# A change to a kernel

A Trainium2 kernel in raw Bass. Each change is traced through the code before it is run; then its result is given, and at the end why.

## The inputs

From the reference program:

~~~python
kernel_name = 'mk_seq_postln_d2_jaxref_r4_341c7e'
~~~

The reference program's inputs, by name, type and shape:

~~~text
L0_attn_x: float32 [4, 512, 512]
L0_attn_qk_w: float32 [512, 512]
L0_attn_vg_w: float32 [1024, 512]
L0_attn_o_w: float32 [512, 512]
L0_attn_a_w: float32 [16, 512]
L0_attn_b_w: float32 [16, 512]
L0_attn_b_bias: float32 [16]
L0_attn_beta_bias: float32 [16]
L0_attn_A_log: float32 [16]
L0_attn_dt_bias: float32 [16]
L0_attn_q_conv_w: float32 [256, 1, 4]
L0_attn_k_conv_w: float32 [256, 1, 4]
L0_attn_v_conv_w: float32 [512, 1, 4]
L0_ffn_gate_weight: float32 [8, 512]
L0_ffn_gate_up_weights: float32 [8, 704, 512]
L0_ffn_down_weights: float32 [8, 512, 352]
L0_ffn_shared_gate_up: float32 [1408, 512]
L0_ffn_shared_down: float32 [512, 704]
L1_attn_in_proj_w: float32 [2048, 512]
L1_attn_conv_w: float32 [1024, 4]
L1_attn_conv_b: float32 [1024]
L1_attn_x_proj_w: float32 [160, 1024]
L1_attn_dt_proj_w: float32 [1024, 128]
L1_attn_dt_proj_b: float32 [1024]
L1_attn_A_log: float32 [1024, 16]
L1_attn_D: float32 [1024]
L1_attn_out_proj_w: float32 [512, 1024]
L1_ffn_W_up: float32 [2048, 512]
L1_ffn_W_gate: float32 [2048, 512]
L1_ffn_W_down: float32 [512, 2048]
~~~

## The kernel

This version passes the check below. Parts that the changes do not touch are left out, as marked.

~~~python
from contextlib import ExitStack
import numpy as np
import concourse.bass as bass
from concourse import mybir
F32 = mybir.dt.float32
F32R = mybir.dt.float32r
BF16 = mybir.dt.bfloat16
U32 = mybir.dt.uint32
ALU = mybir.AluOpType
ACT = mybir.ActivationFunctionType
AX_X = mybir.AxisListType.X
ds = bass.ds
P = 128
B, T, D = 4, 512, 512
KT = D // P
NTOK = B * T
H, DK, DV = 16, 16, 32
CH = 16
NCH = T // CH
HG = 2
TL = HG * B
SCALE = DK ** -0.5
NQKV = 8
NPROJ = 12
E, FE = 8, 352
# ... lines 26 to 29 left out
BLK = 2 * P
NBLK = (2 * NTOK - E) // BLK + E
NH = 2 * NBLK
# ... lines 33 to 46 left out
    def link(self, ins):
        self.n += 1
        ins.then_inc(self.sem, 1)
        self.eng.wait_ge(self.sem, self.base + self.n)
def build(nc, a, out):
    ctx = ExitStack()
    with ctx:
# ... lines 54 to 94 left out
        KQ = view(0, 8192, "p (s l t) -> p s l t", s=2, l=TL)
        QT = view(8192, 4096, "p (l t) -> p l t", l=TL)
        LT = view(12288, 4096, "p (l t) -> p l t", l=TL)
        LTB = view(16384, 4096, "p (l t) -> p l t", l=TL)
        O = view(12288, 8192, "p (g h t) -> p g h t", g=HG, h=8)
        MT = view(20480, 4096, "p (l t) -> p l t", l=TL)
        AT = view(24576, 4096, "p (l t) -> p l t", l=TL)
        xin = view(20480, 8192, "p (k t) -> p k t", k=KT)
        V = view(28672, 8192, "p (l c v) -> p l c v", l=TL, c=NCH)
        V16 = view(28672, 8192, "p (g n v) -> p g n v", g=HG, n=B * NCH)
        wproj = view(28672, 6144, "p (c k m) -> p c k m", c=NPROJ, k=KT)
        vtok = view(28672 + 6144, 2048, "p (t c) -> p t c", t=KT)
        EX = 36864
        acc = view(EX, 1024, "p (s t) -> p s t", s=2)
        qks = view(EX + 1024, 2048, "p (c t) -> p c t", c=4)
        sq = view(EX + 3072, 2048, "p (c t) -> p c t", c=4)
        gst = view(EX + 5120, 2048, "p (c t) -> p c t", c=4)
        vst = view(EX + 7168, 2048, "p (c t) -> p c t", c=4)
        rows = view(EX + 9216, 1024, "p (s t) -> p s t", s=2)
# ... lines 114 to 122 left out
        tmpA = sb("tmpA", [P, 4, 512])
        dec = sb("dec", [P, 4, TL * NCH])
        bcol, nbg, gC, dcol = (dec[:, i].rearrange("p (l c) -> p l c", l=TL) for i in range(4))
        tA = tmpA[:].rearrange("p a t -> p (a t)")
        S = tA[:, 0:512].rearrange("p (s l v) -> p s l v", s=2, l=TL)
        R = tA[:, 512:1024].rearrange("p (s l v) -> p s l v", s=2, l=TL)
        Vn = tA[:, 1024:1536].rearrange("p (s l v) -> p s l v", s=2, l=TL)
        kst = tA[:, 1536:1792].rearrange("p (g m) -> p g m", g=HG)
# ... lines 131 to 137 left out
        selk = const(2 * 32).rearrange("p (c h) -> p c h", c=2)
        selkT = const(2 * P).rearrange("p (c m) -> p c m", c=2)
        bones = const(P)
        delta = const(T)
# ... lines 142 to 145 left out
        convw = const(NQKV * 4).rearrange("p (c j) -> p c j", c=NQKV)
        hp = const(4)
# ... lines 148 to 152 left out
        epsc = sb("epsc", [P, 4])
# ... lines 154 to 158 left out
        negA = sb("negA", [H, 1])
        bb = sb("bb", [48, 1])
        wab2 = sb("wab2", [P, KT, 48])
        psum = ctx.enter_context(nc.psum_tensor("psum", [P, 8, 512], F32))
        g_scr = scratch("g_scr", (B, P, 4 * T))
        v_tok = scratch("v_tok", (B, T, H * DV))
        w_exp = scratch("w_exp", (E, P, WGU))
        x_scr = scratch("x_scr", (NBLK * BLK, D))
        o_scr = scratch("o_scr", (NBLK * BLK, D))
        o_fm = scratch("o_fm", (B, H * DV, T))
        m_scr = scratch("m_scr", (P, TL * T))
        t_scr = scratch("t_scr", (P, TL * T))
        names = """consts xload wload conv_mm first_ok conv_ok qs_ok g_mm g_free g_out vt_out ab_mm gt_mm gt_a gt_d
        gt_row sq_ok nrm_mm std_ok rinv_ok bc_mm bc_used ab_used dch ach pch ini kx_ok g1_mm g_ev m_out
        m_in t_out t_in v_in pt_ok kx2_ok qx_ok tx_ok ax_ok kt_mm kdx_ok ks_mm r_ok tr_mm vn_ok st_mm
        s_ok o_mm o_ok osq_ok ostd_ok og_ok ms_mm kst_ok kst_mm xl_in on2 orv y_mm x_ok zr_out rl_out mk_ok sc_out gt_in0 gt_in1 ln_mean ln_c
# ... lines 175 to 187 left out
        for new, old, at in (
                ("xt_mm", "conv_mm", NQKV * B), ("xt_ok", "first_ok", NQKV * B), ("rk_mm", "gt_mm", B), ("sl_ok", "gt_row", B),
                ("rk_ini", "sq_ok", B), ("sh_mm", "nrm_mm", B), ("sx_ok", "std_ok", B), ("wh_ok", "rinv_ok", B),
                ("wl_ok", "bc_mm", 4 * B), ("bx_mm", "g_mm", 8 * B), ("bxh_ok", "ab_mm", 2 * B), ("bxl_ok", "gt_a", 2 * B),
                ("bg_mm", "gt_d", 2 * B), ("bu_mm", "qs_ok", NQKV * B), ("bs_ok", "kx_ok", NCH), ("ba_ok", "kx2_ok", NCH),
# ... lines 193 to 197 left out
                ("tg_in3", "o_out0", 16), ("td_in0", "o_out1", 16), ("td_in1", "o_out2", 16), ("oo_out0", "g_out", 64), ("oo_out1", "vt_out", 64)):
            renew(new, old, at)
        lnsq = tmpA[:]
# ... lines 201 to 227 left out
        both = view(46336, 128, "p (t e) -> p t e", t=NT)
# ... lines 229 to 233 left out
        jota = view(47008, NBLK)
        c_of, nb_of, cb_of, st_of, ones8 = (view(47032 + E * i, E) for i in range(5))
        eidf = view(47072, NBLK)
        slot_i = r_ix[:].rearrange("p t e -> p (t e)")
        eid_i = sb("eid_i", [P, NBLK], U32)
# ... lines 239 to 250 left out
        spe = tmpA[:].rearrange("p c t -> p (c t)")
# ... lines 252 to 283 left out
        def root_act(act, q):
            act.wait_ge(s["ln_var"], q + 1)
            nc.scalar.activation(lnstd, psum[:, 7], ACT.Sqrt, bias=epsc[:, 1:2]).then_inc(s["ln_std"], 1)
# ... lines 287 to 289 left out
        def center_dve(dve, q):
            v = nc.vector
            xb = x[:, :, (q % B) * T:(q % B + 1) * T]
            dve.wait_ge(s["ln_mean"], q + 1)
            v.tensor_tensor(xb, xb, psum[:, 7].unsqueeze(1).broadcast_to([P, KT, T]), ALU.subtract).then_inc(s["ln_c"], 1)
# ... lines 295 to 297 left out
        def root_inverse_dve(dve, q):
            dve.wait_ge(s["ln_std"], q + 1)
            nc.vector.reciprocal(lnrs, lnstd).then_inc(s["ln_c2"], 1)
        def apply_scale_dve(dve, q):
            xb = x[:, :, (q % B) * T:(q % B + 1) * T]
            dve.wait_ge(s["ln_c2"], q + 1)
            nc.vector.tensor_tensor(xb, xb, lnrs.unsqueeze(1).broadcast_to([P, KT, T]), ALU.mult).then_inc(s["ln_done"], 1)
# ... lines 305 to 307 left out
        def mean_pe(pe, q):
            mm = nc.tensor.matmul
            pe.wait_ge(s["x_ok"], q + 1)
            xb = x[:, :, (q % B) * T:(q % B + 1) * T]
            for k in range(KT):
                ins = mm(psum[:, 7], onesd[:], xb[:, k], start=(k == 0), stop=(k == KT - 1))
# ... lines 314 to 321 left out
        def prepare_sync(sp, part):
            if part < 3:
                for k in range(8 * part, min(8 * part + 8, NBLK)):
                    sp.dma_start(x_scr[BLK * k:BLK * k + BLK].rearrange("(p r) c -> p r c", p=P),
                                 LT[:, 3].unsqueeze(1).broadcast_to([P, 2, D])).then_inc(s["zr_out"], 16)
# ... lines 327 to 336 left out
        def moe_sync(sp):
            def shared(n):
                i, u, back = n % SC, n % 4, 4 if n < NA else 2
                if n in (NA, NA + 1):
                    wait(sp, "bd_mm", 2 * (NBLK - 1))
# ... lines 342 to 377 left out
            for k in range(NBLK):
                if k + 2 < NBLK:
# ... lines 380 to 385 left out
            store(NBLK - 1)
# ... lines 387 to 400 left out
        UN = 4 * NS
# ... lines 402 to 416 left out
        def scan_sync(sp):
# ... lines 418 to 429 left out
            def fill_bc(k):
                if k >= RING:
                    sp.wait_ge(s["hc_ok"], k - RING + 1)
                rows = bc_scr[k // UN].rearrange("(w n) t -> n w t", w=2)[unit(k % UN)[1]]
                sp.dma_start(BC[:, k % RING], rows.partition_broadcast(P)).then_inc(bc_in[k % RING][0], 16)
# ... lines 435 to 478 left out
        def route_consts_pool(pool):
# ... lines 480 to 487 left out
            g.iota(jota, [[1, NBLK]], base=0, channel_multiplier=0, allow_small_or_imprecise_dtypes=True).then_inc(s["rk_ini"], 1)
        def moe_pool(pool):
# ... lines 490 to 497 left out
            wait(pool, "oo_out0", 16 * ((NBLK + 1) // 2))
            wait(pool, "oo_out1", 16 * (NBLK // 2))
# ... lines 500 to 506 left out
            def add_rows(b):
                for t in range(4):
                    i = 4 * b + t
                    wait(pool, "cm_a", 2 * i + 2)
                    nc.gpsimd.tensor_tensor(ytk[:, t], ytk[:, t], G[b][:, t, 1], ALU.add).then_inc(s["cm_ok"], 1)
# ... lines 512 to 543 left out
        def route_exp(act, b):
            act.wait_ge(s["rt_d"], b + 1)
            nc.scalar.activation(r_e, r_e, ACT.Exp).then_inc(s["rt_a"], 1)
        def moe_act(act):
# ... lines 548 to 558 left out
            def round_x(b):
                if b == 2:
                    wait(act, "bd_mm", 2 * (NBLK - 1))
                if b == 3:
                    wait(act, "wl_ok", 4 * NBLK)
# ... lines 564 to 598 left out
            def scale_rows(i):
# ... lines 600 to 603 left out
                for w, o in ((0, ytk[:, t]), (1, G[b][:, t, 1])):
                    nc.scalar.activation(o, G[b][:, t, w], ACT.Identity, scale=wtop[:, w, i:i + 1]).then_inc(s["cm_a"], 1)
# ... lines 606 to 620 left out
            for h in range(NH):
# ... lines 622 to 625 left out
                if nx < NBLK:
# ... lines 627 to 631 left out
                if nx < NBLK:
# ... lines 633 to 649 left out
        def scan_act(act):
            act.sem_inc(s["dt_ok"], 2)
            ch = Chain(act, s["ach2"])
            ch.link(nc.scalar.activation(negA2[:], malog.rearrange("p c n -> p (c n)"), ACT.Exp))
            ch.link(nc.scalar.mul(negA2[:], negA2[:], -1.0))
            ch.link(nc.scalar.mul(dtb2[:], mamc[:, :, 5], 2.0))
            def first_tap(b, c):
# ... lines 657 to 661 left out
                nc.scalar.activation(cacc[:, c % 2], psum[:, 4 + c % 2], ACT.Identity, scale=mamc[:, c, 3:4],
                                     bias=mamc[:, c, 4:5]).then_inc(s["c_first"], 1)
# ... lines 664 to 676 left out
            def dt_in(b, c0):
                for c in (c0, c0 + 1):
# ... lines 679 to 681 left out
                    nc.scalar.activation(dt[:, b % 2, c], psum[:, 4 + c % 2], ACT.Identity, bias=dtb2[:, c:c + 1]).then_inc(s["dt_ok"], 1)
            def exp_half(b, h):
# ... lines 684 to 686 left out
                ch.link(nc.scalar.activation(spe, dt[:, b % 2, 4 * h:4 * h + 4].rearrange("p c t -> p (c t)"), ACT.Abs))
                nc.scalar.activation(spe, spe, ACT.Exp, scale=-1.0).then_inc(s["sp_a"], 1)
            def log_half(b, h):
                act.wait_ge(s["sp_d"], 2 * b + h + 1)
                nc.scalar.activation(spu, spu, ACT.Ln).then_inc(s["sp_a"], 1)
            def decays(b, i):
# ... lines 693 to 695 left out
                for t in range(2):
# ... lines 697 to 699 left out
                    nc.scalar.activation(psum[:, 2 + t], dt[:, b % 2, j + t], ACT.Exp, scale=negA2[:, at:at + 1]).then_inc(s["da_ok"], 1)
# ... lines 701 to 763 left out
        def weight_sums_act(act):
# ... lines 765 to 774 left out
            for j in range(12):
                act.wait_ge(s[f"ab_in{j % 3}"], 16 * (j // 3 + 1))
                nc.scalar.activation(absw[j % 3], absw[j % 3], ACT.Abs, accum_out=tsc[:, j:j + 1]).then_inc(s["ab_ok"], 1)
# ... lines 778 to 780 left out
        def ternary_act(act):
            act.sem_inc(s["t_s"], 1)
            act.sem_inc(s["t_up"], 1)
            def silu(n):
                act.wait_ge(s["t_act"], n + 1)
                act.wait_ge(s["t_g"], n + 1)
                nc.scalar.activation(ts[:, n % 2], psum[:, GT_BANK[n % 2]], ACT.Silu, scale=tsc[:, 15:16]).then_inc(s["t_s"], 1)
            def up(n):
                act.wait_ge(s["t_u"], n + 1)
                nc.scalar.activation(tu[:, n % 2], psum[:, 5], ACT.Identity, scale=tsc[:, 16:17]).then_inc(s["t_up"], 1)
# ... lines 791 to 825 left out
            for i in range(2):
                half = slice(256 * i, 256 * i + 256)
                act.wait_ge(s["ln_var"], q + 1 + i)
                nc.scalar.activation(lnstd[:, half], psum[:, 7 - i, 0:256], ACT.Sqrt, bias=epsc[:, 1:2]).then_inc(s["ln_std"], 1)
        def route_dve(dve, b, ch):
# ... lines 831 to 837 left out
            v.tensor_tensor(r_e, r_top, r_top[:, :, 0:1].broadcast_to([P, 4, E]), ALU.subtract).then_inc(s["rt_d"], 1)
# ... lines 839 to 842 left out
            v.tensor_tensor(both[:, tb], hot[:, 0, tb], hot[:, 1, tb], ALU.add).then_inc(s["mk_ok"], 1)
            dve.wait_ge(s["rt_a"], b + 1)
            ch.link(v.tensor_reduce(r_sum, r_e, AX_X, ALU.add))
            ch.link(v.reciprocal(wtop[:, 0, tb], r_sum))
            ch.link(v.tensor_tensor(wtop[:, 1, tb], r_e[:, :, 1], wtop[:, 0, tb], ALU.mult))
        def slots_dve(dve, ch):
# ... lines 849 to 857 left out
            ch.link(v.tensor_tensor_scan(cum.rearrange(flat), rmask.rearrange(flat), tot, 0.0, ALU.mult, ALU.add))
# ... lines 859 to 862 left out
            ch.link(v.tensor_reduce(nb_of, up, AX_X, ALU.add))
            ch.link(v.tensor_tensor_scan(cb_of, ones8, nb_of, 0.0, ALU.mult, ALU.add))
            ch.link(v.tensor_tensor(st_of, cb_of, nb_of, ALU.subtract))
            ch.link(v.tensor_tensor(cum, cum, tot_e, ALU.subtract))
            ch.link(v.scalar_tensor_tensor(out=cum, in0=st_of.unsqueeze(2).broadcast_to([P, E, NT]), scalar=float(BLK), in1=cum,
                                           op0=ALU.mult, op1=ALU.add))
            ch.link(v.tensor_tensor(tot_t, in_tile, cum.rearrange("p e t -> p t e"), ALU.add))
# ... lines 870 to 872 left out
            ch.link(v.tensor_reduce(slotf.rearrange("p (i t) -> p i t", i=2), own, AX_X, ALU.add))
            v.tensor_copy(slot_i, slotf).then_inc(s["sl_ok"], 1)
            past = rt[:, 0:NBLK * E].rearrange("p (j e) -> p j e", j=NBLK)
            ch.link(v.tensor_tensor(past, jota.unsqueeze(2).broadcast_to([P, NBLK, E]),
                                    cb_of.unsqueeze(1).broadcast_to([P, NBLK, E]), ALU.is_ge))
            ch.link(v.tensor_reduce(eidf, past, AX_X, ALU.add))
            ch.link(v.tensor_scalar(eidf, eidf, float(E - 1), None, ALU.min))
            v.tensor_copy(eid_i[:], eidf).then_inc(s["sl_ok"], 1)
        def residual_only(dve, q):
            xb = x[:, :, (q % B) * T:(q % B + 1) * T]
            dve.wait_ge(s["y_mm"], q + 1)
            nc.vector.tensor_tensor(xb, xb, psum[:, 0:4], ALU.add).then_inc(s["x_ok"], 1)
        def moe_dve(dve, ch):
            v = nc.vector
            def split_gu(n):
# ... lines 888 to 893 left out
                v.tensor_tensor(gul[pair(n)], gu[slot(n)], guh[pair(n)].bitcast(F32), ALU.subtract).then_inc(s["f_gs"], 1)
            def split_dn(n):
# ... lines 896 to 901 left out
                v.tensor_tensor(dnl[pair(n)], dn[slot(n)], dnh[pair(n)].bitcast(F32), ALU.subtract).then_inc(s["f_ds"], 1)
# ... lines 903 to 908 left out
            def rest(n):
# ... lines 910 to 912 left out
                v.tensor_tensor(hal[pair(n)], ha[pair(n)], hah[pair(n)].bitcast(F32), ALU.subtract).then_inc(s["f_hl"], 1)
            def rest_x(b):
                dve.wait_ge(s["xh_ok"], b + 1)
                v.tensor_tensor(xl[b], x[:, :, b * T:(b + 1) * T], xh[b].bitcast(F32), ALU.subtract).then_inc(s["xl_ok"], 1)
            def add_shared(b):
                xb = x[:, :, b * T:(b + 1) * T]
# ... lines 919 to 921 left out
                v.tensor_tensor(xb, xb, psum[:, 0:4], ALU.add).then_inc(s["sx_ok" if b < B - 1 else "x_ok"], 1)
            def lo(k, j):
# ... lines 924 to 926 left out
                v.tensor_tensor(wlo[u][0:p, c0:c1], wraw[u][0:p, c0:c1], whi[u][0:p, c0:c1].bitcast(F32),
                                ALU.subtract).then_inc(s["wl_ok"], 1)
            def tokens_lo(h):
# ... lines 930 to 932 left out
                v.tensor_tensor(xbl[:, h % 2].rearrange("p k t -> p (k t)"), psum[:, 6],
                                xbh[:, h % 2].rearrange("p k t -> p (k t)").bitcast(F32), ALU.subtract).then_inc(s["bxl_ok"], 1)
            def act_lo(h):
# ... lines 936 to 938 left out
                v.tensor_tensor(atl[:, h % 2], psum[:, 7, 0:384], ath[:, h % 2].bitcast(F32), ALU.subtract).then_inc(s["bal_ok"], 1)
# ... lines 940 to 945 left out
            def add_routed(i):
# ... lines 947 to 952 left out
                v.tensor_tensor(xt, xt, psum[:, 6].rearrange("p (k m) -> p k m", k=KT), ALU.add).then_inc(s["x_ok"] if last else s["cx_ok"], 1)
# ... lines 954 to 973 left out
            for h in range(NH):
# ... lines 975 to 980 left out
                if nx < NBLK:
# ... lines 982 to 1008 left out
        def residual_dve(dve, q):
            xb = x[:, :, (q % B) * T:(q % B + 1) * T]
            dve.wait_ge(s["y_mm"], q + 1)
            nc.vector.tensor_tensor(xb, xb, psum[:, 0:4], ALU.add).then_inc(s["x_ok"], 1)
            dve.wait_ge(s["x_ok"], q + 1)
            ln_dve(dve, q)
        def residual_tile(dve, b, m):
            xb = x[:, m, b * T:(b + 1) * T]
# ... lines 1017 to 1021 left out
            nc.vector.tensor_tensor(xb, xb, psum[:, bank], ALU.add).then_inc(s["res_ok" if m < 3 else "x_ok"], 1)
        def scan_dve(dve):
# ... lines 1024 to 1027 left out
            def conv(b, c):
                dve.wait_ge(s["c_first"], NDT * b + c + 1)
                o, ps = cacc[:, c % 2], psum[:, 4 + c % 2]
                for j in (1, 2, 3):
                    ins = v.scalar_tensor_tensor(out=o[:, j:], in0=ps[:, 0:T - j], scalar=mamc[:, c, 3 - j:4 - j],
                                                 in1=o[:, j:], op0=ALU.mult, op1=ALU.add)
# ... lines 1034 to 1036 left out
            def log1p_parts(b, h):
                dve.wait_ge(s["sp_a"], 4 * b + 2 * h + 1)
                ch.link(v.tensor_scalar(spu, spe, 1.0, None, ALU.add))
                v.scalar_tensor_tensor(out=spe, in0=spu, scalar=-1.0, in1=spe, op0=ALU.add, op1=ALU.subtract).then_inc(s["sp_d"], 1)
            def softplus(b, h):
# ... lines 1042 to 1044 left out
                ch.link(v.tensor_tensor(spu, spu, spe, ALU.subtract))
                v.scalar_tensor_tensor(out=d, in0=d, scalar=0.0, in1=spu, op0=ALU.max, op1=ALU.add).then_inc(s["sp_f"], 1)
# ... lines 1047 to 1051 left out
            def scan(b, i):
                k = UN * b + i
                dve.wait_ge(s["db_ok"], k + 1)
                for t in range(2):
                    dve.wait_ge(s["da_ok"], 2 * k + t + 1)
                    v.tensor_tensor_scan(dB[:, k % 4, t], psum[:, 2 + t], dB[:, k % 4, t], 0.0, ALU.mult, ALU.add).then_inc(s["sc"], 1)
# ... lines 1058 to 1064 left out
            def gate(b, c):
                xc, yc = xs[:, b % 2, c], dt[:, b % 2, c]
                dve.wait_ge(s["ys_ok"], NDT * b + c + 1)
                v.scalar_tensor_tensor(out=yc, in0=xc, scalar=mamd[:, c:c + 1], in1=yc, op0=ALU.mult,
                                       op1=ALU.add).then_inc(s["y_ok"], 1)
# ... lines 1070 to 1117 left out
        def scales_dve(dve, ch):
# ... lines 1119 to 1121 left out
            ch.link(v.tensor_reduce(mean, psum[:, 7, 0:12].rearrange("p (w h) -> p w h", h=4), AX_X, ALU.add))
            ch.link(v.tensor_scalar(mean, mean, D / (F1 * D), EPS_T, ALU.mult, ALU.add))
# ... lines 1124 to 1126 left out
        def ternary_dve(dve):
            v = nc.vector
            ch = Chain(dve, s["dch3"])
            def quantise(w, h):
# ... lines 1131 to 1137 left out
                v.scalar_tensor_tensor(out=q, in0=m, scalar=tsc[:, 21 + w:22 + w], in1=tg, op0=ALU.is_lt, op1=ALU.subtract
# ... lines 1139 to 1142 left out
            def rest(n):
                u = n % 4
                dve.wait_ge(s["th_ok"], n + 1)
                v.tensor_tensor(tal[u], ta[:, u % 2], tah[u].bitcast(F32), ALU.subtract).then_inc(s["tl_ok"], 1)
            def rest_x(b, i):
                k = slice(2 * i, 2 * i + 2)
                dve.wait_ge(s["xh_ok"], B + 2 * b + i + 1)
                v.tensor_tensor(txl[:, k], x[:, k, b * T:(b + 1) * T], txh[:, k].bitcast(F32), ALU.subtract).then_inc(s["xl_ok"], 1)
            def residual(b):
                q = 3 * B + b
                xb = x[:, :, b * T:(b + 1) * T]
                dve.wait_ge(s["y_mm"], q + 1)
                v.scalar_tensor_tensor(out=xb, in0=psum[:, 0:4], scalar=tsc[:, 17:18], in1=xb, op0=ALU.mult,
                                       op1=ALU.add).then_inc(s["x_ok"], 1)
# ... lines 1157 to 1192 left out
            for m in range(KT):
                xb = x[:, m, q % B * T:q % B * T + T]
                dve.wait_ge(s["y_mm"], 4 * B + m)
                v.scalar_tensor_tensor(out=xb, in0=psum[:, m], scalar=tsc[:, 17:18], in1=xb, op0=ALU.mult,
                                       op1=ALU.add).then_inc(s["x_ok"], 1)
            for i in range(2):
                xb = x[:, :, q % B * T + 256 * i:q % B * T + 256 * i + 256]
                dve.wait_ge(s["ln_mean"], q + 1 + i)
                v.tensor_tensor(xb, xb, psum[:, 7 - i, 0:256].unsqueeze(1).broadcast_to([P, KT, 256]), ALU.subtract).then_inc(s["ln_c"], 1)
            for i in range(2):
                xb, half = x[:, :, q % B * T + 256 * i:q % B * T + 256 * i + 256], slice(256 * i, 256 * i + 256)
                dve.wait_ge(s["ln_std"], q + 1 + i)
                v.reciprocal(lnrs[:, half], lnstd[:, half]).then_inc(s["ln_c2"], 1)
                dve.wait_ge(s["ln_c2"], q + 1 + i)
                v.tensor_tensor(xb, xb, lnrs[:, half].unsqueeze(1).broadcast_to([P, KT, 256]), ALU.mult).then_inc(s["ln_done"], 1)
# ... lines 1208 to 1603 left out
        def _(sp):
# ... lines 1605 to 1607 left out
            for b in range(B):
                sp.dma_start(xin[:, :, b * T:(b + 1) * T], a["x"][:, :, b * T:(b + 1) * T]).then_inc(s["xload"], 16)
            sp.wait_ge(s["ini"], 5)
            for b in range(B):
                prepare_sync(sp, b)
                sp.wait_ge(s["g_free"], 2 + 8 * b + 4)
                sp.dma_start(g_scr[b], gst.rearrange("p c t -> p (c t)")).then_inc(s["g_out"], 16)
# ... lines 1615 to 1617 left out
            for hg in range(HG):
                for h in range(8):
                    c = (hg * 8 + h) * DV
                    sp.dma_start(V16[16 * h:16 * h + 16, hg],
# ... lines 1622 to 1646 left out
        def _(pool):
            ch = Chain(pool, s["pch"])
            nc.gpsimd.memset(epsc[:, 0:1], EPS_L2).then_inc(s["ini"], 1)
            nc.gpsimd.memset(epsc[:, 1:2], EPS_LN).then_inc(s["ini"], 1)
            nc.gpsimd.memset(epsc[:, 2:3], EPS_RMS).then_inc(s["ini"], 1)
            nc.gpsimd.memset(onesd[:], 1.0 / D).then_inc(s["ini"], 1)
            nc.gpsimd.memset(LT[:, 3], 0.0).then_inc(s["ini"], 1)
            nc.gpsimd.memset(wab2[:, :, 16:32], 0.0).then_inc(s["ini"], 1)
            pool.wait_ge(s["consts"], 16)
            for w in range(2):
                nc.gpsimd.tensor_copy(wab2[:, :, 32 * w:32 * w + H], wab[:, :, H * w:H * w + H]).then_inc(s["ini"], 1)
            pool.wait_ge(s["bc_used"], 4 + 4 * B)
            pool.wait_ge(s["qs_ok"], NQKV * B)
            pool.wait_ge(s["g_out"], 16 * B)
            pool.wait_ge(s["vt_out"], 16 * B)
            def expand(dst, src, i, done):
                nc.gpsimd.tensor_tensor(dst.rearrange("p l (h j) -> p l h j", h=8),
                                        src[:, :, ds(i * CH, CH)].unsqueeze(2).broadcast_to([P, TL, 8, CH]),
                                        bmask.unsqueeze(1).unsqueeze(3).broadcast_to([P, TL, 8, CH]),
                                        ALU.mult).then_inc(done, 1)
            with pool.Fori(0, NCH // 2) as half:
                for u in range(2):
                    c = 2 * half
                    pool.wait_ge(s["g1_mm"], c + u + 1)
                    expand(KX[:, u], KQ[:, 0], c + u, s["kx_ok"])
            pool.wait_ge(s["g1_mm"], 2 + NCH)
            pool.wait_ge(s["ab_ok"], 12)
            with pool.Fori(0, NCH // 2) as half:
                for u in range(2):
                    c = 2 * half
                    pool.wait_ge(s["kt_mm"], c + u + 1)
                    pool.wait_ge(s["r_ok"], c + u + 2)
                    expand(KX[:, u], KQ[:, 0], c + u, s["kx2_ok"])
                    pool.wait_ge(s["o_mm"], c + u + 1)
                    expand(QX[:, u], QT, c + u, s["qx_ok"])
            for b in range(B):
                u = b % 2
                pool.wait_ge(s[f"ol_in{u}"], 32 * (b // 2 + 1))
                if b == 1:
                    route_consts_pool(pool)
                nc.gpsimd.tensor_tensor(gl[:, u], gl[:, u], ot[:, u], ALU.mult).then_inc(s["og_ok"], 1)
            moe_pool(pool)
            scan_pool(pool)
            ternary_pool(pool)
        @block.scalar
        def _(act):
            ch = Chain(act, s["ach"])
            act.wait_ge(s["ini"], 4)
            act.sem_inc(s["o_ok"], 2)
            act.wait_ge(s["consts"], 16)
            act.sem_inc(s["g_free"], 2)
# ... lines 1698 to 1705 stand in the diff
                        if c >= 2 or b:
                            act.wait_ge(s["qs_ok"], NQKV * b + c - 1)
                        nc.scalar.activation(acc[:, c % 2], psum[:, 4 + c % 4], ACT.Identity,
                                             scale=convw[:, c, 3:4]).then_inc(s["first_ok"], 1)
                    if c:
                        if c == 1 and b:
                            act.wait_ge(s["bc_used"], 4 + 4 * b)
                        act.wait_ge(s["conv_ok"], 2 + NQKV * b + c)
                        dst = qks[:, c - 1] if c <= 4 else vst[:, c - 5]
# ... lines 1715 to 1741 stand in the diff
                if b:
                    act.wait_ge(s["vt_out"], 16 * b)
                for i in range(4):
                    act.wait_ge(s["g_mm"], 8 * b + 4 + i + 1)
                    nc.scalar.copy(vtok[:, :, i * P:(i + 1) * P],
                                   psum[:, 4 + i].rearrange("p (t c) -> p t c", t=4)).then_inc(s["g_free"], 1)
            weight_sums_act(act)
            with act.Fori(0, NCH // 2) as half:
                for u in range(2):
                    c = 2 * half
                    act.wait_ge(s["ks_mm"], c + u + 1)
                    nc.scalar.copy(kst, psum[:, u, 0:HG * P].rearrange("p (g m) -> p g m", g=HG)).then_inc(s["kst_ok"], 1)
                    act.wait_ge(s["tr_mm"], c + u + 1)
                    nc.scalar.copy(Vn[:, u], psum[:, 6, 256:512].rearrange("p (l v) -> p l v", l=TL)).then_inc(s["vn_ok"], 1)
                    act.wait_ge(s["o_mm"], 2 + c + u + 1)
                    nc.scalar.copy(O[:, :, :, ds((c + u) * CH, CH)],
                                   psum[:, 2:4, 0:P].rearrange("p g (h i) -> p g h i", h=8)).then_inc(s["o_ok"], 1)
            def o_square(b):
                act.wait_ge(s[f"ol_in{b % 2}"], 32 * (b // 2 + 1))
                if b:
                    act.wait_ge(s["ms_mm"], 4 * b)
                nc.scalar.activation(osq, ot[:, b % 2], ACT.Square).then_inc(s["osq_ok"], 1)
            def o_root(b):
                if b:
                    act.wait_ge(s["on2"], 4 * b)
                for j in range(4):
                    act.wait_ge(s["ms_mm"], 4 * b + j + 1)
                    nc.scalar.activation(ostd[:, j], psum[:, 4 + j % 2], ACT.Sqrt, bias=epsc[:, 2:3]).then_inc(s["ostd_ok"], 1)
            o_square(0)
            o_root(0)
            for b in range(B):
                if b + 1 < B:
                    o_square(b + 1)
                    o_root(b + 1)
                if b:
                    route_exp(act, b - 1)
                square_act(act, b)
                root_act(act, b)
            route_exp(act, B - 1)
            moe_act(act)
            scan_act(act)
            ternary_act(act)
        @block.vector
# ... lines 1785 to 1791 stand in the diff
            dve.sem_inc(s["bc_used"], 4)
            dve.sem_inc(s["ab_used"], 2)
# ... lines 1794 to 1801 stand in the diff
                    for j in (1, 2, 3):
                        ins = v.scalar_tensor_tensor(out=o[:, j:], in0=ps[:, 0:T - j], scalar=convw[:, c, 3 - j:4 - j],
                                                     in1=o[:, j:], op0=ALU.mult, op1=ALU.add)
# ... lines 1805 to 1853 stand in the diff
                    c = 2 * half
                    dve.wait_ge(s["g1_mm"], 2 + c + u + 1)
                    g = psum[:, u, 0:256].rearrange("p (l i) -> p l i", l=TL)
                    v.tensor_tensor(MT[:, :, ds((c + u) * CH, CH)], g[:, :, 0:CH], LTB[:, :, ds((c + u) * CH, CH)], ALU.mult)
                    v.tensor_tensor(AT[:, :, ds((c + u) * CH, CH)], g[:, :, CH:2 * CH], LT[:, :, ds((c + u) * CH, CH)],
                                    ALU.mult).then_inc(s["g_ev"], 1)
            dve.wait_ge(s["v_in"], 256)
            ch.link(v.tensor_tensor(V, V, bcol.unsqueeze(3).broadcast_to([P, TL, NCH, DV]), ALU.mult))
            dve.wait_ge(s["g_out"], 16 * B)
            dve.wait_ge(s["vt_out"], 16 * B)
            ch.link(v.tensor_copy(PT, dl16.unsqueeze(2).broadcast_to([P, CH, 2 * TL, CH])))
            dve.wait_ge(s["m_in"], 256)
            for i in range(1, CH):
                t = ptmp[:, 0:2 * TL * i * i].rearrange("p (l j m) -> p l j m", l=2 * TL, j=i)
                ch.link(v.tensor_tensor(t, PT[:, 0:i, :, 0:i].rearrange("p j l m -> p l j m"),
                                        PM[:, 0:i, :, i].rearrange("p m l -> p l m").unsqueeze(2).broadcast_to([P, 2 * TL, i, i]),
                                        ALU.mult))
                ch.link(v.tensor_reduce(PT[:, 0:i, :, i].rearrange("p j l -> p l j"), t, AX_X, ALU.add, negate=True))
            dve.sem_inc(s["pt_ok"], 1)
            dve.wait_ge(s["t_in"], 16)
            dve.wait_ge(s["ab_ok"], 12)
            def expand(dst, src, i, done):
                v.tensor_tensor(dst.rearrange("p l (h j) -> p l h j", h=8),
                                src[:, :, ds(i * CH, CH)].unsqueeze(2).broadcast_to([P, TL, 8, CH]),
                                bmask.unsqueeze(1).unsqueeze(3).broadcast_to([P, TL, 8, CH]), ALU.mult).then_inc(done, 1)
            v.memset(S[:, 0], 0.0).then_inc(s["s_ok"], 1)
            with dve.Fori(0, NCH // 2) as half:
                for u in range(2):
                    c = 2 * half
                    i = c + u
                    dve.wait_ge(s["s_ok"], i + 1)
                    v.tensor_tensor(S[:, 1 - u], S[:, u], gC[:, :, ds(i, 1)].broadcast_to([P, TL, DV]), ALU.mult).then_inc(s["dvx"], 1)
# ... lines 1886 to 1891 left out
                    v.tensor_tensor(R[:, u], R[:, u], V[:, :, ds(i, 1), :].rearrange("p l o v -> p l (o v)"), ALU.add).then_inc(s["r_ok"], 1)
# ... lines 1893 to 1898 left out
                    v.tensor_tensor(S[:, 1 - u], S[:, 1 - u], psum[:, 7, 0:256].rearrange("p (l v) -> p l v", l=TL),
                                    ALU.add).then_inc(s["s_ok"], 1)
            def gated(b):
                dve.wait_ge(s["og_ok"], b + 1)
                for j in range(4):
                    dve.wait_ge(s["ostd_ok"], 4 * b + j + 1)
                    v.reciprocal(ostd[:, j], ostd[:, j]).then_inc(s["orv"], 1)
                    dve.wait_ge(s["orv"], 4 * b + j + 1)
                    v.tensor_tensor(ot[:, b % 2, j], ostd[:, j], gl[:, b % 2, j], ALU.mult).then_inc(s["on2"], 1)
            scales_dve(dve, ch)
            gated(0)
            for b in range(B):
                if b + 1 < B:
                    gated(b + 1)
                if b == 0:
                    dve.wait_ge(s["xl_in"], 32)
                residual_only(dve, b)
                if b:
                    route_dve(dve, b - 1, ch)
                center_dve(dve, b)
                scale_dve(dve, b)
            route_dve(dve, B - 1, ch)
            moe_dve(dve, ch)
            scan_dve(dve)
            ternary_dve(dve)
        @block.tensor
        def _(pe):
            mm = nc.tensor.matmul
            pe.wait_ge(s["consts"], 16)
            pe.wait_ge(s["wload"], 48)
            pe.sem_inc(s["g1_mm"], 2)
            pe.sem_inc(s["o_mm"], 2)
            pe.sem_inc(s["kt_mm"], 2)
            pe.sem_inc(s["cw_used"], 2)
            pe.sem_inc(s["red_mm"], 4)
            pe.sem_inc(s["t_dn"], 4)
            for b in range(B):
                pe.wait_ge(s["xload"], 64)
                xb = xin[:, :, b * T:(b + 1) * T]
                def proj(c, bank, done):
# ... lines 1939 to 1951 stand in the diff
                    elif j >= 4:
                        pe.wait_ge(s["conv_ok"], 2 + NQKV * b + j - 4 + 1)
                    elif b:
                        pe.wait_ge(s["g_free"], 2 + 8 * b - 4 + j + 1)
                def gate_tile(i):
                    ring_wait(NQKV + i)
                    proj(NQKV + i, 4 + i, s["g_mm"])
                def values_t(i):
                    ring_wait(NQKV + 4 + i)
                    pe.wait_ge(s["qs_ok"], NQKV * b + 4 + i + 1)
                    for t in range(KT):
                        ins = nc.tensor.transpose(psum[:, 4 + i, t * P:(t + 1) * P], vst[:, i, t * P:(t + 1) * P], ident)
                    ins.then_inc(s["g_mm"], 1)
                def inverse_norms(i):
# ... lines 1966 to 2005 stand in the diff
                    c = 2 * half
                    pe.wait_ge(s["kx_ok"], c + u + 1)
                    pe.wait_ge(s["g_ev"], c + u + 1)
                    for l in range(TL):
                        if l in (2, 4, 6):
                            pace(2, 1)
                        ins = mm(psum[:, u, l * 32:(l + 1) * 32], KX[:, u, l], KQ[:, :, l, ds((c + u) * CH, CH)], start=True, stop=True)
                    ins.then_inc(s["g1_mm"], 1)
            with pe.Fori(0, NCH // 2) as half:
                for u in range(2):
                    c = 2 * half
                    i = c + u
                    pe.wait_ge(s["kx2_ok"], i + 1)
                    pe.wait_ge(s["s_ok"], i + 1)
                    for l in range(TL):
                        q = DV * (l % B)
                        ins = mm(psum[q:q + DV, u, l // B * P:(l // B + 1) * P], S[:, u, l], KX[:, u, l], start=True, stop=True)
                    ins.then_inc(s["ks_mm"], 1)
                    def keys_t(ls):
                        for l in ls:
                            ins = nc.tensor.transpose(psum[:, 4 + l // 4, (l % 4) * P:(l % 4 + 1) * P], KX[:, u, l], ident)
                        return ins
                    pe.wait_ge(s["kdx_ok"], i + 1)
                    keys_t(range(4))
                    pe.wait_ge(s["kst_ok"], i + 1)
                    for g in range(HG):
                        ins = nc.tensor.transpose(psum[:, 6, g * P:(g + 1) * P], kst[:, g], ident)
                    ins.then_inc(s["kst_mm"], 1)
                    keys_t(range(4, TL)).then_inc(s["kt_mm"], 1)
                    pace(u, 3)
                    pe.wait_ge(s["r_ok"], 2 + i + 1)
# ... lines 2037 to 2088 left out
def kernel(**inp):
# ... lines 2090 to 2102 left out
    selk = np.zeros((P, 2, 32), f)
    selkT = np.zeros((P, 2, P), f)
    for c in range(2):
        for h in range(8):
            selk[16 * h:16 * h + 16, c, 8 * c + h] = 1
            for r in (0, 32):
                selkT[r + 8 * c + h, c, 16 * h:16 * h + 16] = 1
    delta = (p[:, None] % CH == tok[None] % CH).astype(f)
# ... lines 2111 to 2116 left out
    convw = conv.reshape(NQKV, P, 4).transpose(1, 0, 2)
    hp = np.zeros((P, 4), f)
    for i, n in enumerate(("L0_attn_dt_bias", "L0_attn_b_bias", "L0_attn_beta_bias", "L0_attn_A_log")):
        hp[:H, i] = g[n]
# ... lines 2121 to 2124 left out
    cst = np.concatenate([flat(np.ascontiguousarray(v)) for v in (
        np.eye(P, dtype=f), selk, selkT, bones, delta, smask, bmask, dl16, iota8, convw, hp,
# ... lines 2127 to 2146 left out
    def gate_up(gt, upw, n):
        t = np.stack([gt.reshape(n, P, KT, P), upw.reshape(n, P, KT, P)])
# ... lines 2149 to 2176 left out
~~~

## The check

Each version is built for the chip and then run in the instruction-level simulator with its race detector on. The run must end, and the outputs must be finite and agree with the reference within bounds. A version can fail by a data race, a semaphore race, a deadlock, NaN or inf, wrong values, a read of memory that it has not written, or a refusal by the build. The simulator fills memory that was never written with NaN and refuses most reads of bytes that still belong to an earlier tile.

## Change 1, to the kernel above

~~~diff
--- before.py
+++ after.py
@@ -1698,8 +1698,20 @@
             ch.link(nc.scalar.activation(small[0:H, 0:1], hp[0:H, 3:4], ACT.Exp))
             ch.link(nc.scalar.mul(negA[:], small[0:H, 0:1], -1.0))
             ch.link(nc.scalar.activation(bb[32:48], hp[0:H, 1:2], ACT.Identity, bias=hp[0:H, 2:3]))
-            gt = [gst[0:H, i] for i in range(4)]
+            gt = [sq[0:H, i] for i in range(4)]
             for b in range(B):
+                act.wait_ge(s["gt_mm"], b + 1)
+                if b:
+                    act.wait_ge(s["nrm_mm"], b)
+                    act.wait_ge(s["ab_mm"], 2 * b)
+                ch.link(nc.scalar.activation(rows[32:48, 1], psum[32:48, 0], ACT.Sigmoid, bias=bb[32:48]))
+                ch.link(nc.scalar.activation(gt[0], psum[0:H, 0], ACT.Identity, bias=hp[0:H, 0:1]))
+                ch.link(nc.scalar.activation(gt[1], gt[0], ACT.Abs))
+                nc.scalar.activation(gt[1], gt[1], ACT.Exp, scale=-1.0).then_inc(s["gt_a"], 1)
+                act.wait_ge(s["gt_d"], 2 * b + 1)
+                nc.scalar.activation(gt[3], gt[2], ACT.Ln).then_inc(s["gt_a"], 1)
+                act.wait_ge(s["gt_d"], 2 * b + 2)
+                nc.scalar.activation(rows[0:H, 0], gt[0], ACT.Exp, scale=negA[:]).then_inc(s["gt_row"], 1)
                 for c in range(NQKV + 1):
                     if c < NQKV:
                         act.wait_ge(s["conv_mm"], NQKV * b + c + 1)
@@ -1715,27 +1727,14 @@
                         nc.scalar.activation(dst, acc[:, (c - 1) % 2], ACT.Silu).then_inc(s["qs_ok"], 1)
                     if c == 4:
                         act.wait_ge(s["qs_ok"], NQKV * b + 4)
+                        act.wait_ge(s["gt_row"], b + 1)
                         nc.scalar.activation(sq, qks, ACT.Square).then_inc(s["sq_ok"], 1)
-                        act.wait_ge(s["gt_mm"], b + 1)
-                        if b:
-                            act.wait_ge(s["g_out"], 16 * b)
-                            act.wait_ge(s["ab_mm"], 2 * b)
-                        ch.link(nc.scalar.activation(rows[32:48, 1], psum[32:48, 2], ACT.Sigmoid, bias=bb[32:48]))
-                        ch.link(nc.scalar.activation(gt[0], psum[0:H, 2], ACT.Identity, bias=hp[0:H, 0:1]))
-                        ch.link(nc.scalar.activation(gt[1], gt[0], ACT.Abs))
-                        nc.scalar.activation(gt[1], gt[1], ACT.Exp, scale=-1.0).then_inc(s["gt_a"], 1)
-                    if c == 5:
-                        act.wait_ge(s["gt_d"], 2 * b + 1)
-                        nc.scalar.activation(gt[3], gt[2], ACT.Ln).then_inc(s["gt_a"], 1)
-                    if c == 6:
+                    if c == 7:
                         act.wait_ge(s["nrm_mm"], b + 1)
-                        if b:
-                            act.wait_ge(s["ab_used"], 2 + 2 * b)
-                        nc.scalar.activation(tmpA[0:64, 3], psum[0:64, 0], ACT.Sqrt, bias=epsc[0:64, 0:1]).then_inc(s["std_ok"], 1)
-                    if c == 7:
-                        act.wait_ge(s["gt_d"], 2 * b + 2)
-                        nc.scalar.activation(rows[0:H, 0], gt[0], ACT.Exp, scale=negA[:]).then_inc(s["gt_row"], 1)
-                act.wait_ge(s["gt_row"], b + 1)
+                        act.wait_ge(s["ab_used"], 2 + 2 * (b + 1))
+                        nc.scalar.activation(tmpA[0:64, 0], psum[0:64, 2], ACT.Sqrt, bias=epsc[0:64, 0:1]).then_inc(s["std_ok"], 1)
+                if b:
+                    act.wait_ge(s["g_out"], 16 * b)
                 for i in range(4):
                     act.wait_ge(s["g_mm"], 8 * b + i + 1)
                     nc.scalar.activation(gst[:, i], psum[:, 4 + i], ACT.Silu).then_inc(s["g_free"], 1)
@@ -1785,7 +1784,7 @@
         def _(dve):
             ch = Chain(dve, s["dch"])
             v = nc.vector
-            gt = [gst[0:H, i] for i in range(4)]
+            gt = [sq[0:H, i] for i in range(4)]
             dve.wait_ge(s["consts"], 16)
             dve.sem_inc(s["conv_ok"], 2)
             dve.sem_inc(s["tl_ok"], 2)
@@ -1794,8 +1793,9 @@
             dve.sem_inc(s["g_ev"], 2)
             dve.sem_inc(s["kdx_ok"], 1)
             dve.sem_inc(s["r_ok"], 2)
+            c3 = "p (c i) -> p c i"
             for b in range(B):
-                for c in range(NQKV):
+                def conv_tile(c):
                     dve.wait_ge(s["first_ok"], NQKV * b + c + 1)
                     o = acc[:, c % 2]
                     ps = psum[:, 4 + c % 4]
@@ -1805,49 +1805,60 @@
                         if j < 3:
                             ch.link(ins)
                     ins.then_inc(s["conv_ok"], 1)
-                    if c == 5:
-                        dve.wait_ge(s["gt_a"], 2 * b + 1)
-                        v.tensor_scalar(gt[2], gt[1], 1.0, None, ALU.add).then_inc(s["gt_d"], 1)
-                        dve.wait_ge(s["gt_d"], 2 * b + 1)
-                        ch.link(v.scalar_tensor_tensor(out=gt[1], in0=gt[2], scalar=-1.0, in1=gt[1], op0=ALU.add, op1=ALU.subtract))
-                        ch.link(v.tensor_scalar(rows[32:48, 1], rows[32:48, 1], 2.0, None, ALU.mult))
-                    if c == 6:
-                        dve.wait_ge(s["gt_a"], 2 * b + 2)
-                        ch.link(v.tensor_tensor(gt[3], gt[3], gt[1], ALU.subtract))
-                        v.scalar_tensor_tensor(out=gt[0], in0=gt[0], scalar=0.0, in1=gt[3], op0=ALU.max,
-                                               op1=ALU.add).then_inc(s["gt_d"], 1)
-                    if c == 7:
-                        dve.wait_ge(s["std_ok"], b + 1)
-                        v.reciprocal(tmpA[0:64, 2], tmpA[0:64, 3]).then_inc(s["rinv_ok"], 1)
-                for i in range(4):
-                    dve.wait_ge(s["bc_mm"], 4 * b + i + 1)
-                    dst = KQ[:, 1 - i // 2, (i % 2) * B + b]
-                    v.scalar_tensor_tensor(out=dst, in0=qks[:, i], scalar=SCALE if i < 2 else 1.0,
-                                           in1=psum[:, (i + 1) % 2], op0=ALU.mult, op1=ALU.mult).then_inc(s["bc_used"], 1)
-                dve.wait_ge(s["bc_used"], 4 + 4 * (b + 1))
-                if b == 3:
-                    dve.wait_ge(s["zr_out"], 16 * NBLK)
-                for hg in range(HG):
-                    l = hg * B + b
+                def decay_scans(hg):
+                    l, pa = hg * B + b, psum[:, 2 - 2 * hg]
+                    a0, a1, gm = tmpA[:, 0], tmpA[:, 1], tmpA[:, 2 + hg]
+                    if b == 3 and hg == 0:
+                        dve.wait_ge(s["zr_out"], 16 * NBLK)
                     dve.wait_ge(s["ab_mm"], 2 * b + hg + 1)
-                    pa, pb = psum[:, 2], psum[:, 3]
-                    a0, a1, gm, t3 = (tmpA[:, i] for i in range(4))
                     ch.link(v.tensor_tensor(a0, pa, smask, ALU.mult))
                     ch.link(v.tensor_tensor(a1, pa, a0, ALU.subtract))
                     ch.link(v.tensor_tensor_scan(LT[:, l], a0, delta, 0.0, ALU.mult, ALU.add))
                     ch.link(v.tensor_tensor_scan(gm, a0, a1, 0.0, ALU.mult, ALU.add))
-                    ch.link(v.tensor_tensor(QT[:, l], KQ[:, 1, l], gm, ALU.mult))
+                    ch.link(v.tensor_tensor(LTB[:, l], LT[:, l], delta, ALU.subtract))
+                def decay_columns(hg):
+                    l, pb = hg * B + b, psum[:, 3 - 2 * hg]
+                    t3, gm = tmpA[:, 1], tmpA[:, 2 + hg]
                     ch.link(v.tensor_tensor(t3, gm, delta, ALU.mult))
-                    c3 = "p (c i) -> p c i"
                     ch.link(v.tensor_reduce(nbg[:, l], t3.rearrange(c3, i=CH), AX_X, ALU.add))
                     ch.link(v.tensor_tensor(t3, pb, delta, ALU.mult))
                     ch.link(v.tensor_reduce(bcol[:, l], t3.rearrange(c3, i=CH), AX_X, ALU.add))
                     ch.link(v.scalar_tensor_tensor(out=nbg[:, l], in0=nbg[:, l], scalar=-1.0, in1=bcol[:, l],
                                                    op0=ALU.mult, op1=ALU.mult))
-                    ch.link(v.tensor_tensor(LTB[:, l], LT[:, l], delta, ALU.subtract))
                     ch.link(v.tensor_copy(gC[:, l], gm.rearrange(c3, i=CH)[:, :, CH - 1]))
                     ch.link(v.tensor_copy(dcol[:, l], LT[:, l].rearrange(c3, i=CH)[:, :, CH - 1]))
                     v.tensor_tensor(LTB[:, l], LTB[:, l], pb, ALU.mult).then_inc(s["ab_used"], 1)
+                dve.wait_ge(s["gt_a"], 2 * b + 1)
+                v.tensor_scalar(gt[2], gt[1], 1.0, None, ALU.add).then_inc(s["gt_d"], 1)
+                dve.wait_ge(s["gt_d"], 2 * b + 1)
+                ch.link(v.scalar_tensor_tensor(out=gt[1], in0=gt[2], scalar=-1.0, in1=gt[1], op0=ALU.add, op1=ALU.subtract))
+                ch.link(v.tensor_scalar(rows[32:48, 1], rows[32:48, 1], 2.0, None, ALU.mult))
+                dve.wait_ge(s["gt_a"], 2 * b + 2)
+                ch.link(v.tensor_tensor(gt[3], gt[3], gt[1], ALU.subtract))
+                v.scalar_tensor_tensor(out=gt[0], in0=gt[0], scalar=0.0, in1=gt[3], op0=ALU.max,
+                                       op1=ALU.add).then_inc(s["gt_d"], 1)
+                conv_tile(0)
+                conv_tile(1)
+                decay_scans(0)
+                conv_tile(2)
+                decay_columns(0)
+                conv_tile(3)
+                conv_tile(4)
+                decay_scans(1)
+                conv_tile(5)
+                decay_columns(1)
+                conv_tile(6)
+                dve.wait_ge(s["std_ok"], b + 1)
+                v.reciprocal(tmpA[0:64, 1], tmpA[0:64, 0]).then_inc(s["rinv_ok"], 1)
+                conv_tile(7)
+                for i in range(4):
+                    dve.wait_ge(s["bc_mm"], 4 * b + i + 1)
+                    dst = KQ[:, 1 - i // 2, (i % 2) * B + b]
+                    v.scalar_tensor_tensor(out=dst, in0=qks[:, i], scalar=SCALE if i < 2 else 1.0,
+                                           in1=psum[:, 3 - i % 2], op0=ALU.mult, op1=ALU.mult).then_inc(s["bc_used"], 1)
+                dve.wait_ge(s["bc_used"], 4 + 4 * (b + 1))
+                for hg in range(HG):
+                    ch.link(v.tensor_tensor(QT[:, hg * B + b], KQ[:, 1, hg * B + b], tmpA[:, 2 + hg], ALU.mult))
             dve.wait_ge(s["ab_used"], 2 + 2 * B)
             with dve.Fori(0, NCH // 2) as half:
                 for u in range(2):
@@ -1939,13 +1950,20 @@
                     for k in range(KT):
                         ins = mm(psum[:, bank], wproj[:, c, k], xb[:, k], start=(k == 0), stop=(k == KT - 1))
                     ins.then_inc(done, 1)
+                def gate_rows(b):
+                    xb = xin[:, :, b * T:(b + 1) * T]
+                    pe.wait_ge(s["ini"], 8)
+                    if b:
+                        pe.wait_ge(s["ab_used"], 2 + 2 * b)
+                    for k in range(KT):
+                        ins = mm(psum[0:48, 0], wab2[:, k], xb[:, k], start=(k == 0), stop=(k == KT - 1))
+                    ins.then_inc(s["gt_mm"], 1)
                 def spread(hg):
+                    pe.wait_ge(s["gt_row"], b + 1)
                     if hg == 0:
-                        pe.wait_ge(s["gt_row"], b + 1)
-                    else:
-                        pe.wait_ge(s["ab_used"], 2 + 2 * b + 1)
-                    mm(psum[:, 2], selkT[0:H, hg], rows[0:H, 0], start=True, stop=True)
-                    mm(psum[:, 3], selkT[32:48, hg], rows[32:48, 1], start=True, stop=True).then_inc(s["ab_mm"], 1)
+                        pe.wait_ge(s["bc_used"], 4 + 4 * b)
+                    mm(psum[:, 2 - 2 * hg], selkT[0:H, hg], rows[0:H, 0], start=True, stop=True)
+                    mm(psum[:, 3 - 2 * hg], selkT[32:48, hg], rows[32:48, 1], start=True, stop=True).then_inc(s["ab_mm"], 1)
                 def ring_wait(j):
                     if j >= 12:
                         pe.wait_ge(s["g_free"], 2 + 8 * b + j - 12 + 1)
@@ -1966,40 +1984,41 @@
                     if i >= 2:
                         pe.wait_ge(s["bc_used"], 4 + 4 * b + i - 1)
                     r = 32 * (i // 2)
-                    mm(psum[:, (i + 1) % 2], selkT[r:r + 32, i % 2], tmpA[r:r + 32, 2], start=True, stop=True).then_inc(s["bc_mm"], 1)
+                    mm(psum[:, 3 - i % 2], selkT[r:r + 32, i % 2], tmpA[r:r + 32, 1], start=True, stop=True).then_inc(s["bc_mm"], 1)
+                if b == 0:
+                    gate_rows(0)
                 for c in range(NQKV):
                     ring_wait(c)
                     proj(c, 4 + c % 4, s["conv_mm"])
-                    if c == 3:
-                        pe.wait_ge(s["ini"], 8)
-                        pe.wait_ge(s["ab_used"], 2 + 2 * b)
-                        for k in range(KT):
-                            ins = mm(psum[0:48, 2], wab2[:, k], xb[:, k], start=(k == 0), stop=(k == KT - 1))
-                        ins.then_inc(s["gt_mm"], 1)
+                    if c in (2, 3):
+                        spread(c - 2)
                     if c == 6:
                         pe.wait_ge(s["sq_ok"], b + 1)
-                        pe.wait_ge(s["bc_used"], 4 + 4 * b)
+                        pe.wait_ge(s["ab_used"], 2 + 2 * b + 1)
                         for i in range(4):
-                            ins = mm(psum[32 * (i // 2):32 * (i // 2) + 32, 0], selk[:, i % 2], sq[:, i], start=(i % 2 == 0), stop=(i % 2 == 1))
+                            ins = mm(psum[32 * (i // 2):32 * (i // 2) + 32, 2], selk[:, i % 2], sq[:, i], start=(i % 2 == 0), stop=(i % 2 == 1))
                         ins.then_inc(s["nrm_mm"], 1)
                 gate_tile(0)
                 gate_tile(1)
+                if b + 1 < B:
+                    gate_rows(b + 1)
+                gate_tile(2)
+                gate_tile(3)
                 pe.wait_ge(s["rinv_ok"], b + 1)
                 inverse_norms(0)
                 inverse_norms(1)
-                gate_tile(2)
+                values_t(0)
+                values_t(1)
                 inverse_norms(2)
                 inverse_norms(3)
-                spread(0)
-                gate_tile(3)
-                for i in range(4):
-                    values_t(i)
-                spread(1)
+                values_t(2)
+                values_t(3)
             pace_l, pace_r = ident.bitcast(BF16)[:, 0:P], delta.bitcast(BF16)[:, 0:T]
             def pace(bank, n):
                 for _ in range(n):
                     mm(psum[:, bank], pace_l, pace_r, start=True, stop=True)
             pe.wait_ge(s["ab_used"], 2 + 2 * B)
+            pe.wait_ge(s["bc_used"], 4 + 4 * B)
             pace(2, 16)
             with pe.Fori(0, NCH // 2) as half:
                 for u in range(2):
~~~

### Trace

1. The hunks in diff order.
 - ACT: `gt` moves from `gst[0:H]` to `sq[0:H]`. The gate chain moves to the start of each batch and reads bank 0 instead of bank 2.
 - ACT: `Square` gains a `gt_row` wait. The norm `Sqrt` moves to c=7, reads bank 2 and writes `tmpA[0:64, 0]`. The `g_out` wait moves in front of the `gst` writes.
 - DVE: the gate part goes first, and the decays split into `decay_scans` and `decay_columns`, hg=0 on banks 2/3 and hg=1 on banks 0/1. They run between conv tiles. `gm` lives in `tmpA[:, 2+hg]`, the reciprocal goes to `tmpA[0:64, 1]`, and QT is written last.
 - PE: `gate_rows` goes to bank 0, spreads follow proj 2 and 3, norms go to bank 2, broadcasts to banks 3/2, and the tail order is new. A `bc_used` wait is added before `pace(2, 16)`.

2. Does the gate chain collide with other users of `sq`? For b≥1, ACT waits `nrm_mm >= b`, so PE has finished reading the previous `sq`, and that read followed the previous Square. ACT and DVE hand over as gt_a 2b+1, gt_d 2b+1, gt_a 2b+2, gt_d 2b+2. DVE's rewrite of `gt[1]` is linked before it is read. At c=4, Square overwrites `gt[0]` after `act.wait_ge(s["gt_row"], b + 1)`, which follows the Exp that reads it; DVE's reads ended before gt_d 2b+2. This closes.

3. `rows`: ACT rewrites them after `ab_mm >= 2b`, when both spreads of the last batch are done. DVE doubles `rows[32:48, 1]` with a link before its second gt_d, and ACT raises gt_row only after that. PE's `pe.wait_ge(s["gt_row"], b + 1)` in `spread` therefore covers both rows.

4. Bank 0. `gate_rows(0)` writes it first. ACT reads it with linked instructions, and spread(1) overwrites it only after gt_row=b+1. DVE reads it in `decay_scans(1)`. `gate_rows(b + 1)` waits `ab_used >= 2+2(b+1)`: 4 after batch 0, 8 after batch 2. No call is made after b=3, so gt_mm still totals 4. Bank 1 is written only by spread(1); PE already passed the ab_used wait of that batch's gate_rows. The Trainium skill's PSUM page makes simultaneous access to one bank and quadrant by two engines an error, reads included, so each handover must be by completion; here each is.

5. Banks 2 and 3. spread(0) waits `bc_used >= 4+4b`, which is 4 at b=0 (the initial increment) and 16 at b=3. DVE reads both through columns(0). The norms overwrite bank 2 after `ab_used >= 2+2b+1`. The pa reads were linked before that increment. ACT reads bank 2 with Sqrt, then DVE raises rinv_ok. `inverse_norms(0)` takes bank 3 and `inverse_norms(1)` bank 2, both after rinv_ok. i=2 reuses bank 3 after bc_used 4+4b+1, and i=3 reuses bank 2 after 4+4b+2. DVE reads `psum[:, 3 - i % 2]`, the same mapping.

6. tmpA. Scans write slots 0, 1 and 2+hg; columns use slot 1. Sqrt writes slot 0 only after `act.wait_ge(s["ab_used"], 2 + 2 * (b + 1))`, so both heads are done. The reciprocal writes slot 1 after the linked reduce that read t3. PE reads slot 1 rows 0:32 and 32:64, matching the norm layout. The next batch's a0/a1 writes follow DVE's wait for bc_mm 4b+4, so PE has finished reading. Slots 2 and 3 stay untouched until the linked QT multiplies.

7. Does the new order deadlock? Batch 0:
 - PE runs gate_rows and projects 0, 1, 2; ACT and DVE exchange the gate values; gt_row becomes 1. spread(0) needs only that and bc_used 4.
 - DVE does tiles 0 and 1, then waits ab_mm 1, which comes from spread(0); nothing there depends on tile 2.
 - proj 3 and spread(1) do not need DVE's current batch beyond the gate values. proj 4 waits tile 0, proj 5 tile 1, proj 6 tile 2.
 - PE then waits sq_ok, which needs tile 3, and ab_used 3 from columns(0). DVE reaches tile 3 after both, with its tile projected before the wait.
 - DVE tile 4 needs proj 4, and tile 5 needs proj 5, both ahead of the norms. Tile 6 needs proj 6, also ahead.
 - ACT at c=7 needs proj 7, issued after the norms; its Sqrt needs nrm_mm 1 and ab_used 4, raised by columns(1) before tile 6.
 - Only then does DVE leave the std_ok wait, and tile 7 has its first tap since ACT issued that before Sqrt.

8. Tail: gate_tile(0..3) wait tiles 4, 5, 6 and 7. gate_rows(1) needs ab_used 4. inverse_norms(0) and (1) need rinv_ok, raised before tile 7. values_t(0) needs g_free 3, from ACT's gate Silu, which needs g_mm 1. inverse_norms(2) needs a bc_used count that DVE supplies from the first broadcast. No cycle appears. For b≥1, proj 0 waits g_free 2+8b-3, met by ACT's vtok copies in the previous batch, which precede its next gate chain. The g_mm order remains four gates, then four values.

9. `gst`: the new wait `g_out >= 16*b` stands before the Silu writes. SP issues batch b-1's DMA after g_free 2+8(b-1)+4, which does not depend on batch b. The wait closes.

10. Zero source: SP's DMAs read `LT[:, 3]`. That slot is first rewritten with b=3, hg=0, and `dve.wait_ge(s["zr_out"], 16 * NBLK)` precedes it. hg=1 writes slots 4 to 7. NBLK is 23, all issued in parts 0 to 2.

11. QT and LTB order. QT reads `KQ[:, 1, l]` after bc_used 4+4(b+1) and is now written after ab_used. Does any consumer rely on ab_used for it? Pool's first QX expand waits r_ok 2 and o_mm 1, both met by initial increments. It runs after g1_mm 34, however. PE's thirty-second G1 step waits g_ev 32, two of them initial, hence 30 DVE evictions, all issued after the linked QT writes. That closes it. LTB is LT minus delta, linked, then multiplied by pb: the same value as before.

12. After the loop PE waits bc_used 20 before `pace(2, 16)`, so bank 2's last reader is done. Pool's KX writes keep their bc_used, qs_ok, g_out and vt_out waits. The spreads that read `rows` now precede the broadcasts.

13. DVE now reads tmpA slots 2/3 after the final ab_used. The address of `absw` and its load waits are left out; a load over tmpA gated on ab_used alone would race. The printed later writers (`kst`, `S`, `Vn` and `R` among them) come well behind g_ev. No fault can be named from this.

14. Engine legality: the matmul operands start at partitions 0 or 32, and outputs fit one bank. All semaphore totals stay: gt_row 4, bc_mm 16, ab_mm 8, gt_a and gt_d 8. The forecast is a pass. The riskiest access is Sqrt into `tmpA[0:64, 0]` from recycled bank 2, closed by its nrm_mm and ab_used waits; the residual risk is an unseen reader or writer of tmpA gated on ab_used.

Verdict before the run: it passes the check (chance of passing: 86 in 100).

### Result

The version passed the check. It also gave the right result on a Trainium2 chip.

## Why change 1 passed

A near version failed with a data race:

~~~text
PsumBankConflict: PSUM bank conflict (core 0): DVE READ(psum) and the earlier PE WRITE(psum) both use PSUM bank 2, partitions 0-31, and nothing orders them: the earlier instruction is PE instruction #331 and engine DVE is only synchronized with PE instructions through #312.
Prior Instruction I-11841 :  PE Matmult out=[dt.float32@psum_set+1024:[[4096, 128], [1, 512]]] in=[dt.bfloat16@cst_set+1152:[[4504, 128], [1, 512]], dt.bfloat16@cst_set:[[4504, 128], [1, 128]]] start_tensor_calc=True stop_tensor_calc=True tile_size=(128, 128) tile_position=(0, 0) 
[cut]
~~~

From that version to this one:

~~~diff
--- before.py
+++ after.py
@@ -2019,4 +2019,5 @@
                     mm(psum[:, bank], pace_l, pace_r, start=True, stop=True)
             pe.wait_ge(s["ab_used"], 2 + 2 * B)
+            pe.wait_ge(s["bc_used"], 4 + 4 * B)
             pace(2, 16)
             with pe.Fori(0, NCH // 2) as half:
~~~

The weak point is the handover of PSUM bank 2 after the batch loop. The change puts the broadcasts in banks 3 and 2 through `psum[:, 3 - i % 2]`. It also moves both `ab_used` increments of a batch ahead of them, in `decay_columns(0)` and `decay_columns(1)`. So `pe.wait_ge(s["ab_used"], 2 + 2 * B)`, value 10, can pass while DVE still multiplies `qks[:, i]` by bank 2. In the kernel before the change the broadcasts used banks 1 and 0, and the last `ab_used` followed them on DVE, behind `bc_used >= 4 + 4 * (b + 1)`.

The line that now holds it is `pe.wait_ge(s["bc_used"], 4 + 4 * B)`, value 20: the initial 4 plus 16 multiplies. It stands directly before `pace(2, 16)`.

The near version lacks only that line. Its message names a PE Matmult with bfloat16 inputs writing `psum_set+1024`, bank 2, which fits `pace`, and a DVE read of bank 2 that nothing orders with it. The reader is likely the `bc_used` multiply at i=3 of the last batch; the message does not name the instruction. The rule comes from the message and from the Trainium skill's PSUM page: two engines must not be in one bank and quadrant at once. The other reused banks and `tmpA` slots are each handed over by a completion count.

The trace in hindsight. The forecast was right. Step 12 decided it, with `bc_used` 20 before `pace(2, 16)`, though it did not say that `ab_used` had stopped covering the broadcasts, and step 14 ranked the `Sqrt` as riskier. Step 4 is false twice. "PE already passed the ab_used wait of that batch's gate_rows" fails at b=0, where `if b:` skips the wait and bank 1 has no earlier user. "Bank 1 is written only by spread(1)" holds only inside the batch loop: the later `mm(psum[:, u, ...])` writes it at u=1, behind `ab_used` 10. In step 7, "DVE reaches tile 3 after both" cannot include `sq_ok`, which itself needs tile 3; of the two, only `ab_used` 3, raised in `decay_columns(0)`, comes before tile 3 on DVE. The counts of steps 5, 8 and 12 recompute. Step 13 rested on left-out lines about `absw`; the pass reports no race there in the simulator, and the chip run shows only a right result.

To carry over. When a change moves reads to another PSUM bank and moves a semaphore's increments ahead of those reads, check every later writer of that bank that waits on that semaphore, including warm-up matmuls after the loop.
